# A change to a kernel

A Trainium2 kernel in raw Bass. Each change is traced through the code before it is run; then its result is given, and at the end why.

## The inputs

The reference program's inputs, by name, type and shape:

~~~text
x: float32 [1250, 512]
src: int32 [20000]
dst: int32 [20000]
L0_gnn_adj_norm_sp: float32 [1]
L0_gnn_W: float32 [512, 512]
L0_gnn_b: float32 [512]
L0_gnn_gamma: float32 [512]
L0_gnn_beta: float32 [512]
L0_ffn_router_w: float32 [512, 16]
L0_ffn_router_b: float32 [16]
L0_ffn_w1: float32 [16, 512, 256]
L0_ffn_b1: float32 [16, 256]
L0_ffn_w2: float32 [16, 256, 512]
L0_ffn_b2: float32 [16, 512]
L1_gnn_W_qkv: float32 [1536, 512]
L1_gnn_b_qkv: float32 [1536]
L1_gnn_W_ff: float32 [512, 512]
L1_gnn_b_ff: float32 [512]
L1_ffn_ln_scale: float32 [512]
L1_ffn_ln_bias: float32 [512]
L1_ffn_shared_in_w: float32 [2048, 512]
L1_ffn_shared_out_w: float32 [512, 1024]
L1_ffn_shared_out_b: float32 [512]
L1_ffn_expert_in_w: float32 [2048, 512]
L1_ffn_expert_out_weight: float32 [8, 512, 1024]
L1_ffn_expert_out_bias: float32 [8, 512]
L1_ffn_group_gate_w: float32 [2, 512]
L1_ffn_expert_gate_w: float32 [8, 512]
L1_ffn_group_bias: float32 [2]
L1_ffn_expert_bias: float32 [8]
~~~

## The kernel

This version passes the check below. Parts that the changes do not touch are left out, as marked.

~~~python
import numpy as np
import concourse.bass as bass
from concourse import mybir
from contextlib import ExitStack
F32 = mybir.dt.float32
BF16 = mybir.dt.bfloat16
F16 = mybir.dt.float16
U16 = mybir.dt.uint16
I32 = mybir.dt.int32
ALU = mybir.AluOpType
ACT = mybir.ActivationFunctionType
AX = mybir.AxisListType
N = 1250
D = 512
E = 20000
TP = 125
NT = N // TP
ET = E // TP
DC = D // 128
SPANS = [(0, 500), (500, 500), (1000, 250)]
# ... lines 21 to 23 left out
R1, H1 = 16, 256
TOP1 = 4
HEADS, DK = 8, 64
H2 = 1024
G2, EG2 = 2, 4
R2 = G2 * EG2
TOP2 = 2
class OnChip:
    pass
def blocks5(ap):
    return ap.rearrange("p (a b) -> p a b", b=256)[:, :, 0:250]
def five(ap):
    return ap.rearrange("p (a b) -> p a b", b=250)
def adjacency_stage(nc, k, d):
# ... lines 38 to 44 stand in the diff
        edges_f = sb("edges_f", [HALF, 2, 2, TP], F32)
        bounds_q = sb("bounds_q", [HALF, 2, 2], F32)
        spread = sb("spread", [HALF, 2, 2, HALF], F32)
        src_e = sb("src_e", [TP, ET], F32)
        dst_e = sb("dst_e", [TP, ET], F32)
# ... lines 50 to 57 left out
        before = sb("before", [NT, NT], F32)
# ... lines 59 to 62 left out
        RING = 4
# ... lines 64 to 82 left out
        table_done = sem("table_done")
# ... lines 84 to 88 left out
        turned = sem("turned")
        turned_copied = sem("turned_copied")
        with nc.Block() as block:
# ... lines 92 to 103 left out
            def _(pool):
# ... lines 105 to 114 left out
                pool.affine_select(out=k.IDENT[:, :], in_=k.IDENT[:, :], compare_op=ALU.not_equal, fill=1.0,
                                   base=0, pattern=[[-1, 128]], channel_multiplier=1).then_inc(ident_done, 1)
                pool.affine_select(out=before[:, :], in_=before[:, :], compare_op=ALU.is_gt, fill=0.0,
                                   base=0, pattern=[[1, NT]], channel_multiplier=-1).then_inc(ident_done, 1)
# ... lines 119 to 263 left out
def normalise_rows_vector(nc, k, dve, src, dst, s, done):
# ... lines 265 to 272 left out
    for t in range(NT):
        nc.vector.tensor_scalar(dst[:, t, :], src[:, t, :], k.MV[:, t, 0:1], k.RSTD[:, t:t + 1],
                                ALU.subtract, ALU.mult).then_inc(done, 1)
# ... lines 276 to 278 left out
def turn_rows_tensor(nc, k, pe, banks, rows_done, turned, taken):
    for t in range(NT):
        pe.wait_ge(rows_done, t + 1)
        if t >= len(banks):
            pe.wait_ge(taken, t - len(banks) + 1)
        for c in range(DC):
            last = nc.tensor.transpose(banks[t % len(banks)][:, c * TP:(c + 1) * TP],
                                       k.XN[:, t, c * 128:(c + 1) * 128], k.IDENT[0:TP, 0:TP])
        last.then_inc(turned, 1)
def turn_rows_scalar(nc, k, act, banks, turned, taken):
    for t in range(NT):
        act.wait_ge(turned, t + 1)
        nc.scalar.activation(k.XT[:, :, t * TP:(t + 1) * TP],
                             banks[t % len(banks)][:, 0:DC * TP].rearrange("p (c n) -> p c n", n=TP),
                             ACT.Copy).then_inc(taken, 1)
def norm_semaphores(sem, name):
    s = OnChip()
    s.stats, s.moments, s.std, s.rstd = sem(name + "_stats"), sem(name + "_moments"), sem(name + "_std"), sem(name + "_rstd")
    return s
# ... lines 298 to 304 stand in the diff
        column_var = pb("column_var", [128, 512], F32)
        SQ = ctx.enter_context(nc.sbuf_tensor("SQ", [TP, 2, D], F32))
        GAIN = ctx.enter_context(nc.sbuf_tensor("GAIN", [TP, D], F32))
        MEAN = ctx.enter_context(nc.sbuf_tensor("MEAN", [TP, D], F32))
        norm = norm_semaphores(sem, "g")
        rows_done, agg_mm, agg_taken = sem("g_rows_done"), sem("agg_mm"), sem("agg_taken")
# ... lines 311 to 314 left out
        with nc.Block() as block:
            @block.vector
            def _(dve):
# ... lines 318 to 320 left out
                dve.wait_ge(agg_taken, 3 * DC)
                for t in range(NT):
                    dve.wait_ge(z_mm, t + 1)
                    nc.vector.tensor_tensor(Z[:, t, :], bank[t % 6][0:TP, :], k.ROWS[:, 0, :], ALU.add).then_inc(z_done, 1)
                dve.wait_ge(mean_mm, 1)
                nc.vector.tensor_scalar(MEAN[:, :], column_mean[0:TP, :], 1.0 / N, None, ALU.mult).then_inc(mean_done, 1)
# ... lines 327 to 397 left out
                for t in range(NT):
                    pe.wait_ge(squared, t + 1)
                    nc.tensor.matmul(column_var[0:TP, :], k.ONES[0:TP, 0:TP], SQ[:, t % 2, :], start=t == 0,
                                     stop=t == NT - 1).then_inc(var_mm, 1)
GROUP = 256
# ... lines 403 to 411 stand in the diff
        self.RANK = sb("RANK", [TP, NT, experts], F32)
        self.SEL = sb("SEL", [TP, NT, experts], F32)
        self.GATE = sb("GATE", [TP, NT, experts], F32)
        self.SLOT = sb("SLOT", [TP, NT, experts], F32)
        self.PICK = sb("PICK", [TP, top, NT, experts], F32)
        self.WORK = sb("WORK", [TP, top, NT, experts], F32)
        self.PAIR = sb("PAIR", [TP, experts, experts], F32)
        self.OVER = sb("OVER", [TP, experts, 4], F32)
        self.TOTAL = sb("TOTAL", [TP, experts], F32)
        self.TAB = sb("TAB", [TP, 3, experts], F32)
        self.TABI = sb("TABI", [1, 3, experts], I32)
        self.AT = sb("AT", [TP, top, NT], F32)
        self.INDEX = sb("INDEX", [TP, top, NT], I32)
        self.WEIGHT = sb("WEIGHT", [TP, top, NT], F32)
        self.lower_done, self.selected, self.counted = sem("lower_done"), sem("selected"), sem("counted")
        self.step, self.table_done, self.index_done = sem("step"), sem("table_done"), sem("index_done")
    def gpsimd(self, nc, pool):
        pool.memset(self.LOWER[:, :, :], 1.0).then_inc(self.lower_done, 1)
        pool.memset(self.EARLIER[:, :], 1.0).then_inc(self.lower_done, 1)
        pool.wait_ge(self.lower_done, 2)
        pool.affine_select(out=self.LOWER[:, :, :], in_=self.LOWER[:, :, :], compare_op=ALU.is_gt, fill=0.0, base=0,
                           pattern=[[1, self.R], [-1, self.R]], channel_multiplier=0).then_inc(self.lower_done, 1)
        pool.affine_select(out=self.EARLIER[:, :], in_=self.EARLIER[:, :], compare_op=ALU.is_gt, fill=0.0, base=0,
                           pattern=[[1, TP]], channel_multiplier=-1).then_inc(self.lower_done, 1)
    def tensor(self, nc, pe, k, places, totals):
        R = self.R
        pe.wait_ge(self.lower_done, 4)
        pe.wait_ge(self.selected, 1)
        flat = self.SEL[:, :, :].rearrange("p t e -> p (t e)")
        nc.tensor.matmul(places[0:TP, 0:NT * R], self.EARLIER[:, :], flat, start=True, stop=False)
        for s in range(1, NT):
            nc.tensor.matmul(places[0:TP, s * R:NT * R], k.ONES[0:TP, 0:TP], flat[:, 0:(NT - s) * R], start=False, stop=s == NT - 1)
        for t in range(NT):
            last = nc.tensor.matmul(totals[0:TP, 0:R], k.ONES[0:TP, 0:TP], self.SEL[:, t, :], start=t == 0, stop=t == NT - 1)
        last.then_inc(self.counted, 1)
    def vector(self, nc, dve, places, totals):
        R, K = self.R, self.K
        n = [0]
        def chain(instruction):
            n[0] += 1
            instruction.then_inc(self.step, 1)
            dve.wait_ge(self.step, n[0])
# ... lines 454 to 467 left out
        nc.vector.tensor_copy(self.TABI[:, :, :], self.TAB[0:1, :, :]).then_inc(self.table_done, 1)
# ... lines 469 to 475 left out
        nc.vector.tensor_copy(self.INDEX[:, :, :], self.AT[:, :, :]).then_inc(self.index_done, 1)
# ... lines 477 to 479 left out
    def row(self, engine, e):
        return engine.value_load(self.TABI[0:1, 0, bass.ds(e, 1)], min_val=0, max_val=N * self.K)
    def groups(self, engine, e):
        return engine.value_load(self.TABI[0:1, 1, bass.ds(e, 1)], min_val=1, max_val=(N + GROUP - 1) // GROUP)
    def base(self, engine, e):
        return engine.value_load(self.TABI[0:1, 2, bass.ds(e, 1)], min_val=0, max_val=groups_max(self.R, self.K) - 1)
def mixture_stage(nc, k, d):
# ... lines 487 to 493 stand in the diff
    rows_in = nc.dram_tensor("m_rows_in", (N * TOP1 + 5 * GROUP, D), F32, kind="Internal").ap()
    rows_out = nc.dram_tensor("m_rows_out", (N * TOP1 + 5 * GROUP, D), F32, kind="Internal").ap()
    with ctx:
        W1 = [sb(f"W1_{p}", [128, DC, H1], F32) for p in range(2)]
        W2 = [sb(f"W2_{p}", [128, HC, D], F32) for p in range(2)]
        B1 = [sb(f"B1_{p}", [128, HC], F32) for p in range(2)]
        SLOTS = sb("SLOTS", [128, SB, D], F32)
        SLOTST = sb("SLOTST", [128, DC, GROUP], F32)
        HID = sb("HID", [128, HC, GROUP], F32)
        OUT = sb("OUT", [128, SB, D], F32)
        RES = sb("RES", [TP, BACK, D], F32)
        ZERO = sb("ZERO", [128, D], F32)
        B2 = sb("B2", [R1, D], F32)
        RW = sb("RW", [128, DC, R1], F32)
        RB = sb("RB", [TP, R1], F32)
        LG = sb("LG", [TP, NT, R1], F32)
# ... lines 510 to 516 stand in the diff
        rows_done, turned, taken = sem("m_rows_done"), sem("m_turned"), sem("m_taken")
        w_ready = [sem(f"w_ready{p}") for p in range(2)]
        small_in, logit_mm, zero_done, pad_in = sem("small_in"), sem("logit_mm"), sem("zero_done"), sem("pad_in")
        vstep, shifted, exped, gates = sem("m_vstep"), sem("shifted"), sem("exped"), sem("gates")
        gates_turned, gates_copied, bias_mm, bias_added = sem("gates_turned"), sem("gates_copied"), sem("bias_mm"), sem("bias_added")
        sent, slots_in = sem("m_sent"), sem("slots_in")
        slots_turned, slots_copied, hid_mm, hid_done = sem("slots_turned"), sem("slots_copied"), sem("hid_mm"), sem("hid_done")
        y_mm, y_copied, out_stored, pool_passed = sem("y_mm"), sem("y_copied"), sem("out_stored"), sem("m_pool_passed")
        passed = sem("m_passed")
        back_in = [sem(f"back_in{i}") for i in range(BACK)]
        back_added = sem("back_added")
        w1v = d["w1"].rearrange("e (c p) h -> e p c h", p=128)
        w2v = d["w2"].rearrange("e (c p) f -> e p c f", p=128)
        with nc.Block() as block:
            @block.sync
            def _(sp):
                sp.dma_start(RW[:, :, :], d["router_w"].rearrange("(c p) e -> p c e", p=128)).then_inc(small_in, 16)
                sp.dma_start(RB[:, :], d["router_b"].rearrange("(a n) -> a n", a=1).to_broadcast([TP, R1])).then_inc(small_in, 16)
                sp.dma_start(B2[:, :], d["b2"]).then_inc(small_in, 16)
                sp.wait_ge(zero_done, 1)
                for s in range(SB):
                    sp.dma_start(rows_in[N * TOP1 + 128 * s:N * TOP1 + 128 * (s + 1), :], ZERO[:, :]).then_inc(pad_in, 16)
# ... lines 539 to 541 left out
                with sp.Fori(0, R1) as e:
                    row, groups, base = D1.row(sp, e), D1.groups(sp, e), D1.base(sp, e)
# ... lines 544 to 546 left out
                last_base, last_groups = D1.base(sp, R1 - 1), D1.groups(sp, R1 - 1)
# ... lines 548 to 552 left out
            def _(pool):
# ... lines 554 to 567 left out
                with pool.Fori(1, R1 // 2) as u:
                    for p in range(2):
                        done = D1.base(pool, 2 * u + p - 1)
# ... lines 571 to 573 left out
                last_base, last_groups = D1.base(pool, R1 - 1), D1.groups(pool, R1 - 1)
# ... lines 575 to 583 left out
            def _(dve):
# ... lines 585 to 590 left out
                mine = LG[:, :, :].unsqueeze(3).to_broadcast([TP, NT, R1, R1])
                other = LG[:, :, :].unsqueeze(2).to_broadcast([TP, NT, R1, R1])
                beat = BEAT[:, 0, :, :].rearrange("p t (i j) -> p t i j", j=R1)
# ... lines 594 to 642 left out
            def _(act):
# ... lines 644 to 651 left out
                def copy_slots(g):
                    act.wait_ge(slots_turned, g + 2)
                    for s in range(SB):
                        nc.scalar.activation(SLOTST[:, :, s * 128:(s + 1) * 128], tbank[s][:, :].rearrange("p (c n) -> p c n", n=128),
                                             ACT.Copy).then_inc(slots_copied, 1)
                act.sem_inc(out_stored, 16)
                copy_slots(0)
                with act.Fori(0, R1 // 2) as u:
                    for p in range(2):
                        row, groups, base = D1.row(act, 2 * u + p), D1.groups(act, 2 * u + p), D1.base(act, 2 * u + p)
# ... lines 662 to 671 left out
            def _(pe):
# ... lines 673 to 695 left out
                def turn_slots(g):
                    pe.wait_ge(slots_in, 16 * g + 16)
                    for s in range(SB):
                        for c in range(DC):
                            last = nc.tensor.transpose(tbank[s][:, c * 128:(c + 1) * 128], SLOTS[:, s, c * 128:(c + 1) * 128], k.IDENT[:, :])
                    last.then_inc(slots_turned, 1)
                turn_slots(0)
                with pe.Fori(0, R1 // 2) as u:
                    for p in range(2):
                        groups, base = D1.groups(pe, 2 * u + p), D1.base(pe, 2 * u + p)
                        with pe.Fori(base, base + groups) as g:
                            pe.wait_ge(w_ready[p], 48 * u + 48)
                            pe.wait_ge(slots_copied, SB * g + SB)
# ... lines 709 to 714 left out
                            pe.wait_ge(hid_done, HC * g + HC)
                            for s in range(SB):
                                pe.wait_ge(y_copied, SB * g + s + 1)
                                for h in range(HC):
                                    last = nc.tensor.matmul(ybank[s][:, :], HID[:, h, s * 128:(s + 1) * 128], W2[p][:, h, :],
                                                            start=h == 0, stop=h == HC - 1)
                                last.then_inc(y_mm, 1)
def attention_stage(nc, k, d):
# ... lines 723 to 729 stand in the diff
    with ctx:
        WQKV = sb("WQKV", [128, 3, DC, 128], F32)
        WFF = sb("WFF", [128, D], F32)
        BQK = sb("BQK", [128, 2], F32)
# ... lines 734 to 750 left out
        rows_done, turned, taken = sem("a_rows_done"), sem("a_turned"), sem("a_taken")
# ... lines 752 to 758 left out
        bank = lambda i: score[:, 512 * i:512 * (i + 1)] if i < 3 else turn[:, i - 3, :]
        turn_banks = [bank(i) for i in range(6)]
        with nc.Block() as block:
# ... lines 762 to 856 left out
            def _(pe):
# ... lines 858 to 861 left out
                with pe.Fori(0, PAIRS) as i:
# ... lines 863 to 919 left out
                    for t in range(NT):
# ... lines 921 to 923 left out
                            pe.wait_ge(ff_added, NT * i + t - 2 + 3)
                        nc.tensor.matmul(bank(t % 3)[0:TP, :], MSGT[:, t * TP:(t + 1) * TP], WFF[:, :], start=True, stop=True).then_inc(ff_mm, 1)
                pe.wait_ge(ff_added, NT * PAIRS + 3)
def feedforward_stage(nc, k, d):
# ... lines 928 to 966 stand in the diff
            @block.sync
            def _(sp):
                for j, row in enumerate((d["ln_scale"], d["ln_bias"], d["shared_out_b"])):
                    sp.dma_start(ROW[:, j, :], row.rearrange("(a n) -> a n", a=1).to_broadcast([TP, D])).then_inc(small_in, 16)
# ... lines 971 to 1002 stand in the diff
                dve.wait_ge(rows1, NT)
                normalise_rows_vector(nc, k, dve, k.XN, k.XN, norm2, rows2)
                dve.wait_ge(small_in, 96)
                for t in range(NT):
                    dve.wait_ge(rows2, t + 1)
                    nc.vector.tensor_tensor(k.XN[:, t, :], k.XN[:, t, :], ROW[:, 0, :], ALU.mult).then_inc(scaled_rows, 1)
                for t in range(NT):
                    dve.wait_ge(scaled_rows, t + 1)
                    nc.vector.tensor_tensor(k.XN[:, t, :], k.XN[:, t, :], ROW[:, 1, :], ALU.add).then_inc(rows_done, 1)
                n = [0]
                def chain(instruction):
                    n[0] += 1
                    instruction.then_inc(vs, 1)
                    dve.wait_ge(vs, n[0])
                dve.wait_ge(logit_mm, 1)
# ... lines 1018 to 1024 left out
                chain(nc.vector.tensor_tensor(P4[:, 2, :, :], P4[:, 0, :, :], P4[:, 1, :, :], ALU.add))
                chain(nc.vector.tensor_reduce(COL[:, 0, :], P4[:, 2, :, :], AX.X, ALU.max))
                chain(nc.vector.tensor_tensor(P4[:, 0, :, :], P4[:, 2, :, :], COL[:, 0, :].unsqueeze(2).to_broadcast([TP, NT, EG2]), ALU.subtract))
                dve.wait_ge(exped, 1)
                chain(nc.vector.tensor_reduce(COL[:, 0, :], P4[:, 1, :, :], AX.X, ALU.add))
# ... lines 1030 to 1047 stand in the diff
                chain(nc.vector.tensor_scalar(COL[:, 1, :], COL[:, 0, :], 1e-8, None, ALU.add))
# ... lines 1049 to 1105 stand in the diff
                    for c in range(DC):
# ... lines 1107 to 1159 stand in the diff
        def _(sp):
            sp.dma_start(d["out"].rearrange("(t p) c -> p t c", p=TP), k.X[:, :, :]).then_inc(stored, 16)
            sp.wait_ge(stored, 16)
def program(nc, d):
    with ExitStack() as ctx:
        sb = lambda n, s, t: ctx.enter_context(nc.sbuf_tensor(n, s, t))
        k = OnChip()
        k.X = sb("X", [TP, NT, D], F32)
        k.XN = sb("XN", [TP, NT, D], F32)
        k.XT = sb("XT", [128, DC, N], F32)
        k.IDENT = sb("IDENT", [128, 128], F32)
# ... lines 1171 to 1176 left out
        k.x_in = ctx.enter_context(nc.semaphore("x_in"))
        k.gnn_w_in = ctx.enter_context(nc.semaphore("gnn_w_in"))
        stop = d.get("stop", 4)
        with ExitStack() as graph:
            k.A16 = graph.enter_context(nc.sbuf_tensor("A16", [TP, NT, N], U16))
            k.M = graph.enter_context(nc.sbuf_tensor("M", [TP, NT, N], BF16))
            with ExitStack() as gnn:
# ... lines 1184 to 1191 stand in the diff
            if stop == 2:
                return finish_stage(nc, k, d)
            attention_stage(nc, k, d)
            if stop == 3:
                return finish_stage(nc, k, d)
# ... lines 1197 to 1235 left out
~~~

## The check

Each version is built for the chip and then run in the instruction-level simulator with its race detector on. The run must end, and the outputs must be finite and agree with the reference within bounds. A version can fail by a data race, a semaphore race, a deadlock, NaN or inf, wrong values, a read of memory that it has not written, or a refusal by the build. The simulator fills memory that was never written with NaN and refuses most reads of bytes that still belong to an earlier tile.

## Change 1, to the kernel above

~~~diff
--- before.py
+++ after.py
@@ -38,7 +38,7 @@
     ctx = ExitStack()
     sb = lambda n, s, t: ctx.enter_context(nc.sbuf_tensor(n, s, t))
     pb = lambda n, s, t: ctx.enter_context(nc.psum_tensor(n, s, t))
-    sem = lambda n: ctx.enter_context(nc.semaphore(n))
+    sem = lambda n: nc.alloc_semaphore(name=n)
     HALF = ET // 2
     with ctx:
         edges_i = sb("edges_i", [HALF, 2, 2, TP], I32)
@@ -298,7 +298,7 @@
 def graph_stage(nc, k, d):
     ctx = ExitStack()
     pb = lambda n, s, t: ctx.enter_context(nc.psum_tensor(n, s, t))
-    sem = lambda n: ctx.enter_context(nc.semaphore(n))
+    sem = lambda n: nc.alloc_semaphore(name=n)
     with ctx:
         bank = [pb(f"gbank{i}", [128, 512], F32) for i in range(6)]
         column_mean = pb("column_mean", [128, 512], F32)
@@ -403,9 +403,9 @@
 def groups_max(experts, top):
     return N * top // GROUP + experts
 class Dispatch:
-    def __init__(self, nc, ctx, name, experts, top):
+    def __init__(self, nc, k, ctx, name, experts, top):
         sb = lambda n, s, t: ctx.enter_context(nc.sbuf_tensor(name + n, s, t))
-        sem = lambda n: ctx.enter_context(nc.semaphore(name + n))
+        sem = lambda n: nc.alloc_semaphore(name=name + n)
         self.R, self.K = experts, top
         self.LOWER = sb("LOWER", [TP, experts, experts], F32)
         self.EARLIER = sb("EARLIER", [TP, TP], F32)
@@ -487,7 +487,7 @@
     ctx = ExitStack()
     sb = lambda n, s, t: ctx.enter_context(nc.sbuf_tensor(n, s, t))
     pb = lambda n, s, t: ctx.enter_context(nc.psum_tensor(n, s, t))
-    sem = lambda n: ctx.enter_context(nc.semaphore(n))
+    sem = lambda n: nc.alloc_semaphore(name=n)
     HC = H1 // 128
     SB = GROUP // 128
     BACK = 8
@@ -510,7 +510,7 @@
         GT = sb("GT", [R1, N], F32)
         COL = sb("COL", [TP, 3, NT], F32)
         BEAT = sb("BEAT", [TP, 2, NT, R1 * R1], F32)
-        D1 = Dispatch(nc, ctx, "m_", R1, TOP1)
+        D1 = Dispatch(nc, k, ctx, "m_", R1, TOP1)
         bank = [pb(f"mbank{i}", [128, 512], F32) for i in range(8)]
         ybank, tbank, hbank = bank[0:4], bank[4:6], bank[6:8]
         norm = norm_semaphores(sem, "m")
@@ -723,7 +723,7 @@
     ctx = ExitStack()
     sb = lambda n, s, t: ctx.enter_context(nc.sbuf_tensor(n, s, t))
     pb = lambda n, s, t: ctx.enter_context(nc.psum_tensor(n, s, t))
-    sem = lambda n: ctx.enter_context(nc.semaphore(n))
+    sem = lambda n: nc.alloc_semaphore(name=n)
     PAIRS = HEADS // 2
     UNITS = 2 * NT
     SCALE = 1.0 / float(np.sqrt(DK))
@@ -928,39 +928,58 @@
     ctx = ExitStack()
     sb = lambda n, s, t: ctx.enter_context(nc.sbuf_tensor(n, s, t))
     pb = lambda n, s, t: ctx.enter_context(nc.psum_tensor(n, s, t))
-    sem = lambda n: ctx.enter_context(nc.semaphore(n))
+    sem = lambda n: nc.alloc_semaphore(name=n)
     HC = H2 // 128
+    HALF = H2 // 512
     GE = G2 + R2
+    SB = GROUP // 128
+    BACK = 8
+    RING = 3
+    rows_in = nc.dram_tensor("f_rows_in", (N * TOP2 + 5 * GROUP, H2), F32, kind="Internal").ap()
+    rows_out = nc.dram_tensor("f_rows_out", (N * TOP2 + 5 * GROUP, D), F32, kind="Internal").ap()
     with ctx:
         WIN = [sb(f"WIN{p}", [128, 2, DC, 128], F32) for p in range(2)]
         WOUT = [sb(f"WOUT{p}", [128, HC, D], F32) for p in range(2)]
         HID = sb("HID2", [128, HC, N], F32)
-        SILU = [sb(f"SILU{p}", [128, 500], F32) for p in range(2)]
+        HIDN = sb("HIDN", [TP, RING, H2], F32)
+        SILU = [sb(f"SILU{p}", [128, 512], F32) for p in range(2)]
+        LATE = sb("LATE", [128, 9216], F32)
+        WEX = LATE[:, 0:2 * H2 * DC].rearrange("p (c f) -> p c f", c=DC)
+        SLOTS = LATE[:, 0:SB * H2].rearrange("p (s f) -> p s f", s=SB)
+        SLOTST = LATE[:, 2048:2048 + HC * GROUP].rearrange("p (c n) -> p c n", c=HC)
+        OUT = LATE[:, 4096:4096 + SB * D].rearrange("p (s f) -> p s f", s=SB)
+        RES = LATE[0:TP, 5120:5120 + BACK * D].rearrange("p (b f) -> p b f", b=BACK)
         ROW = sb("ROW2", [TP, 3, D], F32)
         GW = sb("GW", [128, DC, GE], F32)
         GB = sb("GB", [TP, GE], F32)
         EB = sb("EB", [R2, D], F32)
         LG = sb("LG2", [TP, NT, GE], F32)
-        BEST = sb("BEST", [TP, 3, NT], F32)
+        BEST = sb("BEST", [TP, 2, NT], F32)
         P4 = sb("P4", [TP, 4, NT, EG2], F32)
         COL = sb("COL2", [TP, 3, NT], F32)
         RANK = sb("RANK2", [TP, NT, EG2], F32)
         BEAT = sb("BEAT2", [TP, 2, NT, EG2 * EG2], F32)
         LOWER = sb("LOWER2", [TP, EG2, EG2], F32)
-        GATE = sb("GATE2", [TP, NT, R2], F32)
-        CNT = sb("CNT", [TP, NT, R2], F32)
-        CT = sb("CT", [R2, N], F32)
+        CT = k.XN[0:R2, :, :].rearrange("p t c -> p (t c)")[:, 0:N]
+        D2 = Dispatch(nc, k, ctx, "f_", R2, TOP2)
         bank = [pb(f"fbank{i}", [128, 512], F32) for i in range(8)]
         norm, norm2 = norm_semaphores(sem, "f"), norm_semaphores(sem, "f2")
         rows1, rows2, scaled_rows, rows_done = sem("f_rows1"), sem("f_rows2"), sem("f_scaled"), sem("f_rows_done")
         turned, taken = sem("f_turned"), sem("f_taken")
-        small_in, lower_done, lower_half, logit_mm = sem("f_small_in"), sem("f_lower"), sem("f_lower_half"), sem("f_logit_mm")
+        small_in, lower_done, compared, logit_mm, zero_done, pad_in = sem("f_small_in"), sem("f_lower"), sem("f_compared"), sem("f_logit_mm"), sem("f_zero"), sem("f_pad_in")
         win_in = [sem(f"win_in{p}") for p in range(2)]
         wout_in = [sem(f"wout_in{p}") for p in range(2)]
-        vs, exped, gates, shared_bias = sem("f_vs"), sem("f_exped"), sem("f_gates"), sem("shared_bias")
+        wex_in = sem("wex_in")
+        vs, exped, shared_bias = sem("f_vs"), sem("f_exped"), sem("shared_bias")
         cnt_turned, cnt_copied, cb_mm, cb_added = sem("cnt_turned"), sem("cnt_copied"), sem("cb_mm"), sem("cb_added")
-        in_mm, silu_done, hid_done, y_mm, y_added = sem("in_mm"), sem("silu_done"), sem("f_hid_done"), sem("f_y_mm"), sem("f_y_added")
-        stored = sem("stored")
+        ex_mm, ex_silu, ex_done = sem("ex_mm"), sem("ex_silu"), sem("ex_done")
+        sent = [sem(f"f_sent{i}") for i in range(RING)]
+        in_mm, silu_done, hid_done, shared_mm, shared_added = sem("in_mm"), sem("silu_done"), sem("f_hid_done"), sem("shared_mm"), sem("shared_added")
+        slots_in = [sem(f"f_slots_in{s}") for s in range(SB)]
+        slots_turned, slots_copied = [sem(f"f_slots_turned{s}") for s in range(SB)], [sem(f"f_slots_copied{s}") for s in range(SB)]
+        y_mm, y_copied, out_stored, passed = sem("f_y_mm"), sem("f_y_copied"), sem("f_out_stored"), sem("f_passed")
+        back_in = [sem(f"f_back_in{i}") for i in range(BACK)]
+        back_added, stored = sem("f_back_added"), sem("stored")
         winv = d["in_w"].rearrange("w (c p) (s j q) -> w j p s c q", p=128, s=2, q=128)
         woutv = d["out_w"].rearrange("e (j p) f -> e p j f", p=128)
         with nc.Block() as block:
@@ -971,32 +990,74 @@
                 sp.dma_start(GW[:, :, :], d["gate_w"].rearrange("(c p) e -> p c e", p=128)).then_inc(small_in, 16)
                 sp.dma_start(GB[:, :], d["gate_b"].rearrange("(a n) -> a n", a=1).to_broadcast([TP, GE])).then_inc(small_in, 16)
                 sp.dma_start(EB[:, :], d["expert_out_b"]).then_inc(small_in, 16)
-                sp.dma_start(WOUT[0][:, :, :], woutv[0]).then_inc(wout_in[0], 16)
-                for part in range(2):
-                    for j in range(HC):
-                        n, p = HC * part + j, j % 2
-                        if n >= 2:
-                            sp.wait_ge(in_mm, 6 * (n - 1))
-                        for s in range(2):
-                            sp.dma_start(WIN[p][:, s, :, :], winv[part, j, :, s]).then_inc(win_in[p], 16)
-                with sp.Fori(0, R2 // 2) as u:
-                    for p in range(2):
-                        sp.wait_ge(y_mm, NT * (2 * u + p + 1))
-                        sp.dma_start(WOUT[1 - p][:, :, :], woutv[bass.ds(2 * u + p + 1, 1)].rearrange("o p j f -> p (o j) f")).then_inc(wout_in[1 - p], 16)
-                for t in range(NT):
-                    sp.wait_ge(y_added, NT * R2 + t + 1 + 4)
+                for c in range(DC):
+                    sp.dma_start(WEX[:, c, :], d["in_w"][1, 128 * c:128 * (c + 1), :]).then_inc(wex_in, 16)
+                sp.wait_ge(zero_done, 1)
+                for s in range(SB):
+                    sp.dma_start(rows_in[N * TOP2 + 128 * s:N * TOP2 + 128 * (s + 1), :], HID[:, 0, 0:H2]).then_inc(pad_in, 16)
+                for j in range(HC):
+                    if j >= 2:
+                        sp.wait_ge(in_mm, 6 * (j - 1))
+                    for s in range(2):
+                        sp.dma_start(WIN[j % 2][:, s, :, :], winv[0, j, :, s]).then_inc(win_in[j % 2], 16)
+                sp.wait_ge(pad_in, 16 * SB)
+                sp.wait_ge(D2.table_done, 1)
+                for i in range(RING):
+                    sp.wait_ge(sent[i], 16 * TOP2 * len(range(i, NT, RING)))
+                sp.wait_ge(ex_mm, 2 * HALF * NT)
+                with sp.Fori(0, R2) as e:
+                    row, groups, base = D2.row(sp, e), D2.groups(sp, e), D2.base(sp, e)
+                    with sp.Fori(0, groups) as j:
+                        for s in range(SB):
+                            sp.wait_ge(slots_turned[s], base + j + 1)
+                            sp.dma_start(SLOTS[:, s, :], rows_in[bass.ds(row + GROUP * j + 128 * s, 128), :]).then_inc(slots_in[s], 16)
+                last_base, last_groups = D2.base(sp, R2 - 1), D2.groups(sp, R2 - 1)
+                for s in range(SB):
+                    sp.wait_ge(slots_turned[s], last_base + last_groups + 1)
+                    sp.dma_start(SLOTS[:, s, :], rows_in[0:128, :]).then_inc(slots_in[s], 16)
+                sp.wait_ge(slots_turned[SB - 1], last_base + last_groups + 2)
+                sp.sem_inc(passed, 1)
+                for t in range(NT):
+                    sp.wait_ge(back_added, TOP2 * (t + 1))
                     sp.dma_start(d["out"][t * TP:(t + 1) * TP, :], k.X[:, t, :]).then_inc(stored, 16)
                 sp.wait_ge(stored, 16 * NT)
             @block.gpsimd
             def _(pool):
+                pool.memset(HID[:, 0, 0:H2], 0.0).then_inc(zero_done, 1)
                 pool.memset(LOWER[:, :, :], 1.0).then_inc(lower_done, 1)
                 pool.wait_ge(lower_done, 1)
                 pool.affine_select(out=LOWER[:, :, :], in_=LOWER[:, :, :], compare_op=ALU.is_gt, fill=0.0, base=0,
                                    pattern=[[1, EG2], [-1, EG2]], channel_multiplier=0).then_inc(lower_done, 1)
+                D2.gpsimd(nc, pool)
+                pool.dma_start(WOUT[0][:, :, :], woutv[0]).then_inc(wout_in[0], 16)
+                pool.dma_start(WOUT[1][:, :, :], woutv[1]).then_inc(wout_in[1], 16)
                 pool.wait_ge(small_in, 96)
                 pool.wait_ge(rows1, NT)
                 for t in range(NT):
                     pool.tensor_tensor(k.X[:, t, :], k.X[:, t, :], ROW[:, 2, :], ALU.add).then_inc(shared_bias, 1)
+                pool.wait_ge(D2.index_done, 1)
+                for t in range(NT):
+                    pool.wait_ge(ex_done, HALF * (t + 1))
+                    for r in range(TOP2):
+                        pool.indirect_dma_start(rows_in[0:N * TOP2, :], bass.IndirectOffsetOnAxis(D2.INDEX[:, r, t:t + 1], 0),
+                                                HIDN[:, t % RING, :], None).then_inc(sent[t % RING], 16)
+                pool.wait_ge(shared_mm, NT)
+                pool.dma_start(WOUT[0][:, :, :], woutv[2]).then_inc(wout_in[0], 16)
+                with pool.Fori(1, R2 // 2) as u:
+                    for p in range(2):
+                        done = D2.base(pool, 2 * u + p - 1)
+                        pool.wait_ge(y_mm, SB * done + SB)
+                        pool.sem_inc(passed, 1)
+                        pool.dma_start(WOUT[1 - p][:, :, :], woutv[bass.ds(2 * u + p + 1, 1)].rearrange("o p j f -> p (o j) f")).then_inc(wout_in[1 - p], 16)
+                last_base, last_groups = D2.base(pool, R2 - 1), D2.groups(pool, R2 - 1)
+                pool.wait_ge(out_stored, 16 * (last_base + last_groups) + 16)
+                pool.sem_inc(passed, 1)
+                for n in range(NT * TOP2):
+                    t, r = divmod(n, TOP2)
+                    if n >= BACK:
+                        pool.wait_ge(back_added, n - BACK + 1)
+                    pool.indirect_dma_start(RES[:, n % BACK, :], None, rows_out[0:N * TOP2, :],
+                                            bass.IndirectOffsetOnAxis(D2.INDEX[:, r, t:t + 1], 0)).then_inc(back_in[n % BACK], 16)
             @block.vector
             def _(dve):
                 normalise_rows_vector(nc, k, dve, k.X, k.XN, norm, rows1)
@@ -1030,18 +1091,20 @@
                 chain(nc.vector.reciprocal(COL[:, 1, :], COL[:, 0, :]))
                 chain(nc.vector.tensor_tensor(P4[:, 2, :, :], P4[:, 1, :, :], COL[:, 1, :].unsqueeze(2).to_broadcast([TP, NT, EG2]), ALU.mult))
                 dve.wait_ge(lower_done, 2)
-                for t in range(NT):
-                    mine = P4[:, 2, t, :].unsqueeze(2).to_broadcast([TP, EG2, EG2])
-                    other = P4[:, 2, t, :].unsqueeze(1).to_broadcast([TP, EG2, EG2])
-                    beat = BEAT[:, 0, t, :].rearrange("p (i j) -> p i j", j=EG2)
-                    same = BEAT[:, 1, t, :].rearrange("p (i j) -> p i j", j=EG2)
-                    nc.vector.tensor_tensor(beat, other, mine, ALU.is_gt).then_inc(lower_half, 1)
-                    nc.vector.tensor_tensor(same, other, mine, ALU.is_equal).then_inc(lower_half, 1)
-                dve.wait_ge(lower_half, 2 * NT)
+                mine = P4[:, 2, :, :].unsqueeze(3).to_broadcast([TP, NT, EG2, EG2])
+                other = P4[:, 2, :, :].unsqueeze(2).to_broadcast([TP, NT, EG2, EG2])
+                nc.vector.tensor_tensor(BEAT[:, 0, :, :].rearrange("p t (i j) -> p t i j", j=EG2), other, mine, ALU.is_gt).then_inc(compared, 1)
+                nc.vector.tensor_tensor(BEAT[:, 1, :, :].rearrange("p t (i j) -> p t i j", j=EG2), other, mine, ALU.is_equal).then_inc(compared, 1)
+                dve.wait_ge(compared, 2)
                 chain(nc.vector.tensor_tensor(BEAT[:, 1, :, :], BEAT[:, 1, :, :],
                                               LOWER[:, :, :].rearrange("p i j -> p (i j)").unsqueeze(1).to_broadcast([TP, NT, EG2 * EG2]), ALU.mult))
                 chain(nc.vector.tensor_tensor(BEAT[:, 0, :, :], BEAT[:, 0, :, :], BEAT[:, 1, :, :], ALU.add))
                 chain(nc.vector.tensor_reduce(RANK[:, :, :], BEAT[:, 0, :, :].rearrange("p t (i j) -> p t i j", j=EG2), AX.X, ALU.add))
+                chain(nc.vector.tensor_scalar(COL[:, 0:2, :], BEST[:, :, :], float(-EG2), float(EG2), ALU.mult, ALU.add))
+                for g in range(2):
+                    chain(nc.vector.tensor_tensor(D2.RANK[:, :, EG2 * g:EG2 * (g + 1)], RANK[:, :, :],
+                                                  COL[:, g, :].unsqueeze(2).to_broadcast([TP, NT, EG2]), ALU.add))
+                nc.vector.tensor_scalar(D2.SEL[:, :, :], D2.RANK[:, :, :], TOP2 - 0.5, None, ALU.is_lt).then_inc(D2.selected, 1)
                 chain(nc.vector.tensor_scalar(RANK[:, :, :], RANK[:, :, :], TOP2 - 0.5, None, ALU.is_lt))
                 chain(nc.vector.tensor_tensor(P4[:, 0, :, :], P4[:, 2, :, :], RANK[:, :, :], ALU.mult))
                 chain(nc.vector.tensor_reduce(COL[:, 0, :], P4[:, 0, :, :], AX.X, ALU.add))
@@ -1049,57 +1112,91 @@
                 chain(nc.vector.reciprocal(COL[:, 2, :], COL[:, 1, :]))
                 chain(nc.vector.tensor_tensor(P4[:, 3, :, :], P4[:, 0, :, :], COL[:, 2, :].unsqueeze(2).to_broadcast([TP, NT, EG2]), ALU.mult))
                 for g in range(2):
-                    best = BEST[:, g, :].unsqueeze(2).to_broadcast([TP, NT, EG2])
-                    nc.vector.tensor_tensor(GATE[:, :, EG2 * g:EG2 * (g + 1)], P4[:, 3, :, :], best, ALU.mult).then_inc(gates, 1)
-                    nc.vector.tensor_tensor(CNT[:, :, EG2 * g:EG2 * (g + 1)], RANK[:, :, :], best, ALU.mult).then_inc(gates, 1)
+                    chain(nc.vector.tensor_tensor(D2.GATE[:, :, EG2 * g:EG2 * (g + 1)], P4[:, 3, :, :],
+                                                  BEST[:, g, :].unsqueeze(2).to_broadcast([TP, NT, EG2]), ALU.mult))
+                def expert_rows(t):
+                    if t >= RING:
+                        dve.wait_ge(sent[t % RING], 16 * TOP2 * (t // RING))
+                    for h in range(HALF):
+                        m = HALF * t + h
+                        dve.wait_ge(ex_silu, m + 1)
+                        dve.wait_ge(ex_mm, 2 * m + 2)
+                        nc.vector.tensor_tensor(HIDN[:, t % RING, 512 * h:512 * (h + 1)], SILU[m % 2][0:TP, :], bank[2 * (m % 3) + 1][0:TP, :],
+                                                ALU.mult).then_inc(ex_done, 1)
+                expert_rows(0)
+                D2.vector(nc, dve, bank[6], bank[7])
+                for t in range(1, NT):
+                    expert_rows(t)
+                m = 0
+                for j in range(HC):
+                    for c0, w in SPANS:
+                        dve.wait_ge(silu_done, m + 1)
+                        dve.wait_ge(in_mm, 2 * m + 2)
+                        nc.vector.tensor_tensor(HID[:, j, c0:c0 + w], SILU[m % 2][:, 0:w], bank[2 * (m % 2) + 1][:, 0:w], ALU.mult).then_inc(hid_done, 1)
+                        m += 1
                 dve.wait_ge(shared_bias, NT)
                 for t in range(NT):
-                    dve.wait_ge(cb_mm, t + 1)
-                    nc.vector.tensor_tensor(k.X[:, t, :], k.X[:, t, :], bank[4 + t % 4][0:TP, :], ALU.add).then_inc(cb_added, 1)
-                dve.wait_ge(cb_added, NT)
-                dve.wait_ge(gates, 4)
-                dve.sem_inc(y_added, 4)
-                def hidden(part):
-                    m = 3 * HC * part
-                    for j in range(HC):
-                        for c0, w in SPANS:
-                            dve.wait_ge(silu_done, m + 1)
-                            nc.vector.tensor_tensor(HID[:, j, c0:c0 + w], SILU[m % 2][:, 0:w], bank[2 * (m % 2) + 1][:, 0:w], ALU.mult).then_inc(hid_done, 1)
-                            m += 1
-                hidden(0)
-                for t in range(NT):
-                    dve.wait_ge(y_mm, NT + t + 1)
-                    nc.vector.tensor_tensor(k.X[:, t, :], k.X[:, t, :], bank[4 + t % 4][0:TP, :], ALU.add).then_inc(y_added, 1)
-                dve.wait_ge(y_added, NT + 4)
-                hidden(1)
-                with dve.Fori(0, R2 // 2) as u:
-                    for m in range(2 * NT):
-                        p, t = divmod(m, NT)
-                        dve.wait_ge(y_mm, 2 * NT * (u + 1) + m + 1)
-                        dve.wait_ge(y_added, NT + 2 * NT * u + m + 4)
-                        nc.vector.scalar_tensor_tensor(out=k.X[:, t, :], in0=bank[4 + (m + 2) % 4][0:TP, :],
-                                                       scalar=GATE[:, t, bass.ds(2 * u + p, 1)], in1=k.X[:, t, :],
-                                                       op0=ALU.mult, op1=ALU.add).then_inc(y_added, 1)
+                    dve.wait_ge(shared_mm, t + 1)
+                    nc.vector.tensor_tensor(k.X[:, t, :], k.X[:, t, :], bank[4 + t % 4][0:TP, :], ALU.add).then_inc(shared_added, 1)
+                dve.sem_inc(y_copied, SB)
+                with dve.Fori(0, R2) as e:
+                    groups, base = D2.groups(dve, e), D2.base(dve, e)
+                    with dve.Fori(base, base + groups) as g:
+                        dve.wait_ge(out_stored, 16 * g + 16)
+                        for s in range(SB):
+                            dve.wait_ge(y_mm, SB * g + SB + s + 1)
+                            nc.vector.tensor_copy(OUT[:, s, :], bank[4 + s][:, :]).then_inc(y_copied, 1)
+                dve.wait_ge(shared_added, NT)
+                for n in range(NT * TOP2):
+                    t, r = divmod(n, TOP2)
+                    dve.wait_ge(back_in[n % BACK], 16 * (n // BACK + 1))
+                    if n:
+                        dve.wait_ge(back_added, n)
+                    nc.vector.scalar_tensor_tensor(out=k.X[:, t, :], in0=RES[:, n % BACK, :], scalar=D2.WEIGHT[:, r, t:t + 1],
+                                                   in1=k.X[:, t, :], op0=ALU.mult, op1=ALU.add).then_inc(back_added, 1)
             @block.scalar
             def _(act):
                 normalise_rows_scalar(nc, k, act, norm)
                 normalise_rows_scalar(nc, k, act, norm2)
-                turn_rows_scalar(nc, k, act, bank[4:8], turned, taken)
+                turn_rows_scalar(nc, k, act, bank[0:4], turned, taken)
                 act.wait_ge(vs, 8)
                 nc.scalar.activation(P4[:, 1, :, :], P4[:, 0, :, :], ACT.Exp).then_inc(exped, 1)
+                for m in range(HALF * NT):
+                    act.wait_ge(ex_mm, 2 * m + 1)
+                    if m >= 2:
+                        act.wait_ge(ex_done, m - 1)
+                    nc.scalar.activation(SILU[m % 2][0:TP, :], bank[2 * (m % 3)][0:TP, :], ACT.Silu).then_inc(ex_silu, 1)
+                for m in range(3 * HC):
+                    w = SPANS[m % 3][1]
+                    act.wait_ge(in_mm, 2 * m + 1)
+                    if m >= 2:
+                        act.wait_ge(hid_done, m - 1)
+                    else:
+                        act.wait_ge(ex_done, HALF * NT)
+                    nc.scalar.activation(SILU[m % 2][:, 0:w], bank[2 * (m % 2)][:, 0:w], ACT.Silu).then_inc(silu_done, 1)
                 for g, (t0, n) in enumerate(GROUPS):
                     act.wait_ge(cnt_turned, g + 1)
-                    nc.scalar.activation(CT[:, t0 * TP:(t0 + n) * TP], bank[1 + g][0:R2, 0:n * TP], ACT.Copy).then_inc(cnt_copied, 1)
-                for m in range(2 * 3 * HC):
-                    w = SPANS[m % 3][1]
-                    act.wait_ge(in_mm, 2 * m + 2)
-                    if m >= 2:
-                        act.wait_ge(hid_done, m - 1)
-                    nc.scalar.activation(SILU[m % 2][:, 0:w], bank[2 * (m % 2)][:, 0:w], ACT.Silu).then_inc(silu_done, 1)
+                    nc.scalar.activation(CT[:, t0 * TP:(t0 + n) * TP], bank[g][0:R2, 0:n * TP], ACT.Copy).then_inc(cnt_copied, 1)
+                def copy_slots(g, s):
+                    act.wait_ge(slots_turned[s], g + 2)
+                    for q in range(2):
+                        last = nc.scalar.activation(SLOTST[:, 4 * q:4 * q + 4, s * 128:(s + 1) * 128],
+                                                    bank[2 * s + q][:, :].rearrange("p (c n) -> p c n", n=128), ACT.Copy)
+                    last.then_inc(slots_copied[s], 1)
+                act.sem_inc(out_stored, 16)
+                for s in range(SB):
+                    copy_slots(0, s)
+                with act.Fori(0, R2) as e:
+                    row, groups, base = D2.row(act, e), D2.groups(act, e), D2.base(act, e)
+                    with act.Fori(0, groups) as j:
+                        g = base + j
+                        for s in range(SB):
+                            copy_slots(g + 1, s)
+                        act.wait_ge(y_copied, SB * g + 2 * SB)
+                        act.dma_start(rows_out[bass.ds(row + GROUP * j, GROUP), :].rearrange("(s p) c -> p s c", p=128), OUT[:, :, :]).then_inc(out_stored, 16)
             @block.tensor
             def _(pe):
-                pe.sem_inc(y_mm, NT)
-                turn_rows_tensor(nc, k, pe, bank[4:8], rows_done, turned, taken)
+                turn_rows_tensor(nc, k, pe, bank[0:4], rows_done, turned, taken)
                 pe.wait_ge(taken, NT)
                 pe.wait_ge(small_in, 96)
                 for t in range(NT):
@@ -1107,53 +1204,72 @@
                         last = nc.tensor.matmul(bank[6][0:TP, t * GE:(t + 1) * GE], k.XT[:, c, t * TP:(t + 1) * TP], GW[:, c, :],
                                                 start=c == 0, stop=c == DC - 1)
                 last.then_inc(logit_mm, 1)
-                pe.wait_ge(gates, 4)
+                pe.wait_ge(wex_in, 16 * DC)
+                for t in range(NT):
+                    if t == 1:
+                        D2.tensor(nc, pe, k, bank[6], bank[7])
+                    for h in range(HALF):
+                        m = HALF * t + h
+                        if m >= 3:
+                            pe.wait_ge(ex_done, m - 2)
+                        for s in range(2):
+                            for c in range(DC):
+                                last = nc.tensor.matmul(bank[2 * (m % 3) + s][0:TP, :], k.XT[:, c, t * TP:(t + 1) * TP],
+                                                        WEX[:, c, H2 * s + 512 * h:H2 * s + 512 * (h + 1)], start=c == 0, stop=c == DC - 1)
+                            last.then_inc(ex_mm, 1)
+                pe.wait_ge(ex_done, HALF * NT)
+                pe.wait_ge(zero_done, 1)
+                m = 0
+                for j in range(HC):
+                    pe.wait_ge(win_in[j % 2], 32 * (j // 2 + 1))
+                    for c0, w in SPANS:
+                        if m >= 2:
+                            pe.wait_ge(hid_done, m - 1)
+                        for s in range(2):
+                            for c in range(DC):
+                                last = nc.tensor.matmul(bank[2 * (m % 2) + s][:, 0:w], WIN[j % 2][:, s, c, :], k.XT[:, c, c0:c0 + w],
+                                                        start=c == 0, stop=c == DC - 1)
+                            last.then_inc(in_mm, 1)
+                        m += 1
+                pe.wait_ge(wout_in[0], 16)
+                pe.wait_ge(hid_done, 3 * HC)
                 for g, (t0, n) in enumerate(GROUPS):
                     for t in range(n):
-                        last = nc.tensor.transpose(bank[1 + g][0:R2, t * TP:(t + 1) * TP], CNT[:, t0 + t, :], k.IDENT[0:TP, 0:TP])
+                        last = nc.tensor.transpose(bank[g][0:R2, t * TP:(t + 1) * TP], D2.SEL[:, t0 + t, :], k.IDENT[0:TP, 0:TP])
                     last.then_inc(cnt_turned, 1)
                 pe.wait_ge(cnt_copied, 3)
                 for t in range(NT):
                     if t >= 4:
-                        pe.wait_ge(cb_added, t - 3)
-                    nc.tensor.matmul(bank[4 + t % 4][0:TP, :], CT[:, t * TP:(t + 1) * TP], EB[:, :], start=True, stop=True).then_inc(cb_mm, 1)
-                pe.wait_ge(cb_added, NT)
-                def hidden(part):
-                    m = 3 * HC * part
+                        pe.wait_ge(shared_added, t - 3)
                     for j in range(HC):
-                        n = HC * part + j
-                        pe.wait_ge(win_in[j % 2], 32 * (n // 2 + 1))
-                        for c0, w in SPANS:
-                            if m >= 2:
-                                pe.wait_ge(hid_done, m - 1)
-                            for s in range(2):
-                                for c in range(DC):
-                                    last = nc.tensor.matmul(bank[2 * (m % 2) + s][:, 0:w], WIN[j % 2][:, s, c, :], k.XT[:, c, c0:c0 + w],
-                                                            start=c == 0, stop=c == DC - 1)
-                                last.then_inc(in_mm, 1)
-                            m += 1
-                hidden(0)
-                pe.wait_ge(wout_in[0], 16)
-                pe.wait_ge(hid_done, 3 * HC)
-                for t in range(NT):
-                    if t >= 4:
-                        pe.wait_ge(y_added, t - 3 + 4)
-                    for j in range(HC):
-                        last = nc.tensor.matmul(bank[4 + t % 4][0:TP, :], HID[:, j, t * TP:(t + 1) * TP], WOUT[0][:, j, :],
-                                                start=j == 0, stop=j == HC - 1)
-                    last.then_inc(y_mm, 1)
-                hidden(1)
-                pe.wait_ge(hid_done, 2 * 3 * HC)
+                        nc.tensor.matmul(bank[4 + t % 4][0:TP, :], HID[:, j, t * TP:(t + 1) * TP], WOUT[0][:, j, :], start=j == 0, stop=False)
+                    nc.tensor.matmul(bank[4 + t % 4][0:TP, :], CT[:, t * TP:(t + 1) * TP], EB[:, :], start=False, stop=True).then_inc(shared_mm, 1)
+                for s in range(SB):
+                    pe.sem_inc(slots_turned[s], 1)
+                pe.sem_inc(y_mm, SB)
+                pe.wait_ge(shared_added, NT)
+                pe.wait_ge(D2.table_done, 1)
+                def turn_slots(g, s):
+                    pe.wait_ge(slots_in[s], 16 * g + 16)
+                    for c in range(HC):
+                        last = nc.tensor.transpose(bank[2 * s + c // 4][:, (c % 4) * 128:(c % 4 + 1) * 128], SLOTS[:, s, c * 128:(c + 1) * 128],
+                                                   k.IDENT[:, :])
+                    last.then_inc(slots_turned[s], 1)
+                for s in range(SB):
+                    turn_slots(0, s)
                 with pe.Fori(0, R2 // 2) as u:
-                    for m in range(2 * NT):
-                        p, t = divmod(m, NT)
-                        if t == 0:
-                            pe.wait_ge(wout_in[1 - p], 16 * u + 16 + (16 if p == 1 else 0))
-                        pe.wait_ge(y_added, NT + 2 * NT * u + m + 1)
-                        for j in range(HC):
-                            last = nc.tensor.matmul(bank[4 + (m + 2) % 4][0:TP, :], HID[:, j, t * TP:(t + 1) * TP], WOUT[1 - p][:, j, :],
-                                                    start=j == 0, stop=j == HC - 1)
-                        last.then_inc(y_mm, 1)
+                    for p in range(2):
+                        groups, base = D2.groups(pe, 2 * u + p), D2.base(pe, 2 * u + p)
+                        with pe.Fori(base, base + groups) as g:
+                            pe.wait_ge(wout_in[1 - p], 16 * u + 16 * (p + 1))
+                            for s in range(SB):
+                                pe.wait_ge(slots_copied[s], g + 1)
+                                pe.wait_ge(y_copied, SB * g + s + 1)
+                                for j in range(HC):
+                                    last = nc.tensor.matmul(bank[4 + s][:, :], SLOTST[:, j, s * 128:(s + 1) * 128], WOUT[1 - p][:, j, :],
+                                                            start=j == 0, stop=j == HC - 1)
+                                last.then_inc(y_mm, 1)
+                                turn_slots(g + 1, s)
 def finish_stage(nc, k, d):
     with nc.semaphore("stored") as stored, nc.Block() as block:
         @block.sync
@@ -1184,8 +1300,11 @@
                 k.AT = gnn.enter_context(nc.sbuf_tensor("AT", [TP, NT, N], F32))
                 k.WT = gnn.enter_context(nc.sbuf_tensor("WT", [128, DC, D], F32))
                 k.ROWS = gnn.enter_context(nc.sbuf_tensor("ROWS", [TP, 3, D], F32))
+                before = nc.snapshot_sems()
                 adjacency_stage(nc, k, d)
                 graph_stage(nc, k, d)
+                nc.clear_and_free_semaphores(nc.allocated_since(before))
+                nc.all_engine_barrier()
             if stop == 1:
                 return finish_stage(nc, k, d)
             mixture_stage(nc, k, d)
~~~

### Trace

1. Hunks in order.
 - Six `sem` lambdas become `nc.alloc_semaphore`, and `Dispatch` takes `k`.
 - The feedforward tensors change: HIDN, LATE (viewed as WEX, SLOTS, SLOTST, OUT, RES), CT as a view of `k.XN`, a second Dispatch, and new semaphores.
 - sync: WEX load, zero padding from `HID[:, 0, 0:H2]`, WIN ring, slot loads, stores.
 - gpsimd: memset of HID, scatter, WOUT ring, gather.
 - vector, scalar, tensor: per-token hidden rows, shared part, grouped expert products on banks 0 to 7.
 - program: semaphores are cleared and freed after the graph stages, then a barrier.

2. Semaphores. The feedforward names come to about 69 with D2's six, and the mixture's to about 47. Attention's are partly left out. The Trainium skill's overview gives 256 per core, of which some are reserved. The graph stages' set is cleared after their last Block and before `nc.all_engine_barrier()`. Whether a Block's end synchronises the engines is builder behaviour, and nothing printed contradicts it.

3. SBUF bytes per partition. Large feedforward tensors: WIN 8192, WOUT 32768, HID 40000, HIDN 12288, SILU 4096, LATE 36864, ROW 6144, together 140352. The small ones, EB included, add 4992. D2 adds 4164: LOWER 256, EARLIER 500, four of 320, PICK and WORK 1280, the rest 848. That makes 149508. X, XN, XT, IDENT and a 512-byte ONES add 61984, giving 211492. The limit is about 212992 (208 KiB, the SBUF page). The other tensors of lines 1171 to 1176 are left out. About 1500 bytes remain for them, so the fit is tight but not refuted.

4. LATE offsets. WEX is 2*1024*4 = 8192 words. SLOTS is 0 to 2048, SLOTST 2048 to 4096, OUT 4096 to 5120, RES 5120 to 9216, so the view ends on the last word. Can a slot load overwrite live WEX? SP waits `ex_mm` for 2*2*10 = 40, the last expert-hidden product. OUT and RES follow `y_mm` and `out_stored`, which come later still. Closed.

5. Expert hidden rows. Unit m uses banks 2*(m%3) and the next one. At m=3 PE waits `ex_done` 1, which consumed unit 0; at m=19 it waits 17, unit 16. SILU slot m%2 waits `ex_done` m-1. HIDN at t=3 waits `sent[0]` 32, two full scatters; at t=9 it waits 96, three pairs. PE does t=0 and then D2.tensor, while DVE does `expert_rows(0)` and then D2.vector, so no cycle forms. D2 uses banks 6 and 7, outside 0 to 5.

6. Routing. COL becomes 4-4*BEST, so the chosen group keeps ranks 0 to 3 and the other gets 4 to 7. Below 1.5 two experts remain. Every dependent step is chained. BEST loses index 2; its producer lies in left-out lines, so nothing follows from that.

7. HID has new uses. GpSimd writes `pool.memset(HID[:, 0, 0:H2], 0.0)`. SP waits `zero_done` and issues two DMAs that read `HID[:, 0, 0:H2]` into the padding rows, incrementing `pad_in`. DVE later writes `HID[:, j, c0:c0 + w]`; at m=0 that is j=0, columns 0 to 500, the same bytes. What orders that write after the two DMA reads?
 - DVE waits `silu_done` 1 and `in_mm` 2.
 - PE's first product there waits `ex_done` 20, `zero_done` 1 and `win_in[0]` 32.
 - SP issues the WIN DMAs of j=0 directly after the padding DMAs, with no wait on `pad_in`.
 - `sp.wait_ge(pad_in, 16 * SB)` stands after the whole WIN loop. Its last trip, j=7, waits `in_mm` 36, which already needs m=0 to 15 consumed, all of j=0 written.

 So no semaphore carries padding completion to PE, ACT or DVE before the overwrite. `zero_done` covers the memset alone.

8. Could queue order close it? The Trainium skill's DMA page says a later descriptor's completion on one queue of one engine implies that earlier ones have finished reading. Both transfers are 128-partition, so both use 16 engines, and on the chip `win_in` probably protects the reads. The same page says the ordering an author has is the completion semaphore. A detector that orders accesses by semaphores finds the pair unordered. How this one treats a DMA queue is unstated, so the suspicion stays open as possible.

9. Shared part. CT aliases XN on partitions 0 to 7; the last XN reads are PE's row transposes, finished before `taken` NT. Banks 0 to 2 are reused after `hid_done` 24. Banks 4 to 7 follow `ex_done` 20, which DVE issues after D2.vector. Reuse at t=4 waits `shared_added` 1.

10. Expert loop. Starting values are `slots_turned` 1, `y_mm` 2, `y_copied` 2, `out_stored` 16. At g=0, s=0: `slots_copied` 1, `y_copied` 1, matmul makes `y_mm` 3, DVE waits 3 and copies, `y_copied` 3. At g=1 PE waits 3 for bank 4. SLOTST is rewritten after `slots_turned` 3, issued behind the reading matmul; MATMULs complete in program order. ACT stores after `y_copied` 4, and DVE rewrites OUT after `out_stored` 32. At the end the dummy load feeds the extra turn.

11. Weights. Expert 0 reads WOUT[1] = row 1, expert 1 WOUT[0] = row 2. At u=1, p=0 row 3 enters WOUT[1] after expert 0's products. The last is u=3, p=1, row 8, for expert 7. Counts 16u+16(p+1) agree.

12. Bounds and tail. The farthest slot row is 2500+1024+256 = 3780, the tensor's size. Real reads end by 2756, covered by padding. Gather n=8 waits `back_added` 1; n=19 waits 12. Stores wait 2(t+1). ACT reads TABI after `slots_turned` 2, which PE raises after `table_done`; SP waits it directly. `passed` is raised by two engines but has no printed wait.

13. Weighing. Counts, banks and indices of the new pipeline close. The fault most likely to be met is step 7: the padding DMAs read HID while DVE's overwrite carries no wait on `pad_in`. Second is the narrow SBUF margin of step 3. The forecast is a reported data race on HID, with real doubt because one queue carries both the padding and WIN transfers.

Verdict before the run: it fails with a data race (chance of passing: 45 in 100).

### Result

The version passed the check.

## Why change 1 passed

A near version failed with a semaphore race:

~~~text
SemaphoreRace: DVE (I-5040) waits for semaphore $220 f_sent >= 32, which can be met by Pool (I-4561) (incremented it to 16), Pool (I-4564) (incremented it to 32) and also by Pool (I-4575) (incremented it to 80), Pool (I-4578) (incremented it to 96): on hardware the wait may pass after either.
~~~

From that version to this one (the hunks that bear on the fault; 2 others are left out):

~~~diff
--- before.py
+++ after.py
@@ -973,5 +973,6 @@
         vs, exped, shared_bias = sem("f_vs"), sem("f_exped"), sem("shared_bias")
         cnt_turned, cnt_copied, cb_mm, cb_added = sem("cnt_turned"), sem("cnt_copied"), sem("cb_mm"), sem("cb_added")
-        ex_mm, ex_silu, ex_done, sent = sem("ex_mm"), sem("ex_silu"), sem("ex_done"), sem("f_sent")
+        ex_mm, ex_silu, ex_done = sem("ex_mm"), sem("ex_silu"), sem("ex_done")
+        sent = [sem(f"f_sent{i}") for i in range(RING)]
         in_mm, silu_done, hid_done, shared_mm, shared_added = sem("in_mm"), sem("silu_done"), sem("f_hid_done"), sem("shared_mm"), sem("shared_added")
         slots_in = [sem(f"f_slots_in{s}") for s in range(SB)]
@@ -1004,5 +1003,6 @@
                 sp.wait_ge(pad_in, 16 * SB)
                 sp.wait_ge(D2.table_done, 1)
-                sp.wait_ge(sent, 16 * TOP2 * NT)
+                for i in range(RING):
+                    sp.wait_ge(sent[i], 16 * TOP2 * len(range(i, NT, RING)))
                 sp.wait_ge(ex_mm, 2 * HALF * NT)
                 with sp.Fori(0, R2) as e:
@@ -1039,5 +1041,5 @@
                     for r in range(TOP2):
                         pool.indirect_dma_start(rows_in[0:N * TOP2, :], bass.IndirectOffsetOnAxis(D2.INDEX[:, r, t:t + 1], 0),
-                                                HIDN[:, t % RING, :], None).then_inc(sent, 16)
+                                                HIDN[:, t % RING, :], None).then_inc(sent[t % RING], 16)
                 pool.wait_ge(shared_mm, NT)
                 pool.dma_start(WOUT[0][:, :, :], woutv[2]).then_inc(wout_in[0], 16)
@@ -1115,5 +1117,5 @@
                 def expert_rows(t):
                     if t >= RING:
-                        dve.wait_ge(sent, 16 * TOP2 * (t - RING + 1))
+                        dve.wait_ge(sent[t % RING], 16 * TOP2 * (t // RING))
                     for h in range(HALF):
                         m = HALF * t + h
~~~

The most fragile place is the three-slot `HIDN` ring. When DVE reaches t=3, the scatters of t=0, 1 and 2 may all be in flight, two per token. The near version counted them all on one `sent`. DVE's `dve.wait_ge(sent, 16 * TOP2 * (t - RING + 1))` asks for 32 there. The message says Pool increments to 16 and 32, and also those to 80 and 96, can meet it: in the old code's count, the pairs of t=0 and t=2.

This version raises `sent[t % RING]` and waits `16 * TOP2 * (t // RING)`. At t=3 only t=0's two scatters have been able to raise `sent[0]`. The next pair on it needs `pool.wait_ge(ex_done, HALF * (t + 1))`, which is 8, and DVE supplies counts 7 and 8 only after this wait. So 32 means both have landed; at t=9, 96 means three pairs. SP's final waits are 128, 96 and 96, the full totals.

The deciding rule is the Trainium skill's DMA page: DMAs in flight on one semaphore can fill each other's count, so use one semaphore per in-flight slot. The message applies the same rule.

On a chip. No chip run of this version is shown, and a pass in the simulator leaves that open.

The trace in hindsight. The forecast was wrong. Step 7 found no wait on `pad_in` before DVE overwrites `HID` and treated that as no order. Step 8 held the closing facts, then set them aside by assuming a detector that ignores them. The padding and j=0 `WIN` DMAs share SP's queue and both use 16 engines. The Trainium skill's DMA page says that, on one queue of one engine, a later descriptor's completion implies earlier ones finished reading, and only a finished read is needed before an overwrite. PE waits `pe.wait_ge(win_in[j % 2], 32 * (j // 2 + 1))`, 32 at j=0, and DVE waits `in_mm` 2 behind it. That chain orders the overwrite; that the detector credits it is likely, as the pass shows no pair.

Step 5 gave the right counts, 32 and 96, but not why a later pair cannot fill them, which for the 32 at t=3 is `ex_done` 8. The sums of steps 2 and 3 (69 semaphores, 211492 bytes) recount correctly. The narrow SBUF margin, ranked second, did not make the build refuse.

To carry over. When DMAs feed a ring of slots, check at each wait that every increment of that semaphore which the wait does not count is ordered after the wait or after the increments it counts. For an overwrite after a DMA read, also check whether a waited-for later DMA on the same queue and the same engines already proves the read finished.
